# A change to a kernel

A Trainium2 kernel in Tile for eight cores. Each change is traced through the code before it is run; then its result is given, and at the end why.

## The inputs

From the reference program:

~~~python
kernel_name = 'mk_sandwich_d1_jaxref_r4_1d79c3'
_drawn_inputs = setup_float32
def setup_float32(seed: int=0):
    np.random.seed(seed)
    _w = jnp.asarray
    def _L0_attn_setup():
        import jax, jax.numpy as jnp
        import numpy as np
        B, S, D = (4, 512, 256)
        DK, DV = (256, 256)
        key = jax.random.key(0)
        ks = jax.random.split(key, 5)
        x = jax.random.normal(ks[0], (B, S, D), dtype=jnp.float32)
        scale = 1.0 / np.sqrt(D)
        Wq = jax.random.normal(ks[1], (D, DK), dtype=jnp.float32) * scale
        Wk = jax.random.normal(ks[2], (D, DK), dtype=jnp.float32) * scale
        Wv = jax.random.normal(ks[3], (D, DV), dtype=jnp.float32) * scale
        Wo = jax.random.normal(ks[4], (DV, DV), dtype=jnp.float32) * (1.0 / np.sqrt(DV))
        return {'x': x, 'Wq': Wq, 'Wk': Wk, 'Wv': Wv, 'Wo': Wo}
    _L0_attn_in = _L0_attn_setup()
    def _L0_ffn_setup():
        import jax, jax.numpy as jnp
        import numpy as np
        NUM_OPS, B, T, D = (8, 8, 128, 256)
        key = jax.random.key(0)
        k1, k2, k3, k4 = jax.random.split(key, 4)
        x = jax.random.normal(k1, (B, T, D), dtype=jnp.float32)
        W = jax.random.normal(k2, (NUM_OPS, D, D), dtype=jnp.float32) * 0.02
        b = jnp.zeros((NUM_OPS, D), dtype=jnp.float32)
        logits = 0.001 * jax.random.normal(k3, (NUM_OPS,), dtype=jnp.float32)
        u = jax.random.uniform(k4, (NUM_OPS,), dtype=jnp.float32, minval=1e-06, maxval=1.0 - 1e-06)
        return {'x': x, 'W': W, 'b': b, 'logits': logits, 'u': u}
    _L0_ffn_in = _L0_ffn_setup()
    _d = {'L0_attn_x': _L0_attn_in['x'], 'L0_attn_Wq': _L0_attn_in['Wq'], 'L0_attn_Wk': _L0_attn_in['Wk'], 'L0_attn_Wv': _L0_attn_in['Wv'], 'L0_attn_Wo': _L0_attn_in['Wo'], 'L0_ffn_W': _L0_ffn_in['W'], 'L0_ffn_b': _L0_ffn_in['b'], 'L0_ffn_logits': _L0_ffn_in['logits'], 'L0_ffn_u': _L0_ffn_in['u']}
    _x0 = _d['L0_attn_x']
    _d['L0_attn_x'] = jax.random.normal(jax.random.fold_in(jax.random.key(0), 1), (8, 1024, 256), dtype=_x0.dtype)
    del _x0
    return _d
def setup_float32(seed=0):
    import zlib
    import numpy as np
    out = dict(_drawn_inputs(seed))
    spreads = {'L0_ffn_b': (0.0, 0.1)}
    factors = {}
    for name, (base, spread) in spreads.items():
        noise = np.random.default_rng([zlib.crc32(name.encode()), seed]).standard_normal(out[name].shape)
        drawn = base * np.exp(spread * noise) if base else spread * noise
        out[name] = jnp.asarray(drawn.astype(out[name].dtype))
    for name, factor in factors.items():
        out[name] = (out[name] * factor).astype(out[name].dtype)
    return out
def setup_inputs():
    return {k: jnp.asarray(v).astype(jnp.bfloat16) for k, v in setup_float32(0).items()}
~~~

## The kernel

This version passes the check below.

~~~python
import ml_dtypes
import numpy as np
import concourse.bass as bass
from concourse import mybir
from concourse.libnrt import CoreAddress, get_dma_mask_from_physical, logical_to_physical_core_id
ALL = ("core_a", "core_b", "hbm")
F32 = mybir.dt.float32
BF = mybir.dt.bfloat16
AF = mybir.ActivationFunctionType
OP = mybir.AluOpType
AX = mybir.AxisListType
ENG = mybir.EngineType
EPS = 1e-5
NB = 8
BANKS = {'S': 3, 't': 2, 'u': 3}
VAR = 'COOOOOBB'
PLAN = """
bn_s 1; bn_s 0; w_tr 0 Wq; bn_a 1; bn_a 0; w_tr 1 Wk; w_cph 0 0 v; w_cph 0 1 s; bn_s 2; ln_l 0; w_cph 1 1 s
bn_s 3; w_tr 2 Wv; w_cph 1 0 s; bn_a 2; ln_e 0; c_sum wo 0 v; m_mm; w_cp 2 s; bn_a 3; h 1 v; c_sum wo 1 v
ln_l 1; h 0 v; ln_e 1; c_mean wo; m_cph 1 s; m_cph 0 v; h_tr 0; c_sub wo 0 p; pick 0; h 3 v; h_cp 0 s; b_mm 0
h 2 v; pick 1; c_sub wo 1 v; h_tr 1; pick 2; bn_s 4; b_sq; g_mm 0; h_cp 1 v; vo_mm; bn_a 4; g_cp 0 s; pick 3
bn_s 5; b_tot; g_mm 1; vo_cp s; b_th; pick 4; bn_a 5; pick 5; s_mm 0 0 0; g_cp 1 v; ln_l 2; fetch; v_mm 0
ln_e 2; s_exp 0 0; h 5 v; s_mm 1 2 1; v_cp 0 v; s_mm 1 0 0; s_exp 1 2; h 4 v; v_mm 1; bn_s 7; s_exp 1 0
mask 1; bn_s 6; h_tr 2; v_cp 1 s; bn_a 7; pv 0; h_cp 2 v; pv 1; sq 0 s; c_sum wf 0 v; pv 3; c_sum b 0 v
sq 1 s; r 0 p; bn_a 6; c_mean b; g_mm 2; c_sum wf 1 v; sq 3 s; c_sub b 0 v; r 1 p; c_mean wf; ln_l 3; x1 0
v_mm 2; g_cp 2 s; r 3 p; c_sub wf 1 v; pv 2; x1 1; ln_e 3; c_sub wf 0 p; v_cp 2 s; s_mm 2 4 1; x1 3; sq 2 s
x1_tr 0; h 6 v; s_mm 2 2 0; x1_cp 0 v; var1 3 s; r 2 p; h 7 v; wf_mm; var1 1 v; s_exp 2 4; x1_sq 0 p; x1_tr 3
r1l 3; x1 2; h_tr 3; wf_cp s; mask 2; s_mm 2 0 0; x1_cp 3 v; h_cp 3 v; r1 3; s_exp 2 2; mu2; z 3; var1 2 v
cv 0; z 0; s_exp 2 0; vm 0; x1_tr 2; y 3; g_mm 3; r1c 0; r1l 2; x1_cp 2 v; r1 0; pv 4; sqy 3 v; r1 2; r1l 1
y 0; r2 3 s; z 2; g_cp 3 v; sq 4 s; x1_tr 1; pv 5; sqy 0 s; r 4 p; oa 3; x1_cp 1 s; y 2; ob 3; r1 1
s_mm 3 0 0; r2 0 s; x1 4; sq 5 s; s_mm 3 4 0; oa 0; send 3 0; sqy 2 v; s_exp 3 0; r 5 p; x1_tr 4; var1 4 v
s_mm 3 2 0; r2 2 s; ob 0; s_exp 3 4; oa 2; z 1; x1 5; v_mm 3; s_exp 3 2; send 0 1; y 1; r1l 4; x1_tr 5; ob 2
s_mm 3 6 0; x1_cp 4 v; v_cp 3 s; x1_cp 5 v; sqy 1 v; r1 4; z 4; send 2 2; s_exp 3 6; z 5; y 4; r2 1 p
var1 5 s; pv 7; sqy 4 v; r1l 5; o 1; r2 4 s; r1 5; pv 6; send 1 3; oa 4; sq 7 s; y 5; ob 4; r 7 s; sqy 5 v
sq 6 s; send 4 4; x1 7; r2 5 s; r 6 p; x1_tr 7; var1 7 s; oa 5; x1 6; ob 5; x1_cp 7 s; r1l 7; zn 7; ok 0
sdc 7; send 5 5; var1 6 s; ok 1; rw 7; ok 2; sd 7 v; ok 3; r1l 6; ok 4; zb 7; x1_tr 6; ok 5; sqz 7; x1_cp 6 v
sdc 6; zn 6; r2 7 s; rw 6; sd 6 s; on 7; zb 6; send 7 6; sqz 6; r2 6 s; on 6; send 6 7
"""
R_MIN, R_MAX, LR_MIN = 1e-18, 1e18, 1e-6
SAFE = 87.0
SHIFT = 1.0 / 256
V_EXP = 37
SPLIT = 2
SEMS = ((0, 0), (1, 1), (2, 2), (3, 3), (4, 4), (5, 5), (6, 7), (8, 9))
S_OK, S_LOCAL, N_SEMS = 10, 11, 12
V_SCALE = 2.0 ** -V_EXP
def _eps_columns():
    total = 256 * EPS
    a = np.float32(np.sqrt(total) * 0.98).astype(ml_dtypes.bfloat16)
    b = np.float32(np.sqrt(total - float(a) ** 2)).astype(ml_dtypes.bfloat16)
    return float(a), float(b)
EC = _eps_columns()
def input_shard_spec():
    return {"L0_attn_x": (ALL, None, None)}
def kernel(tc, ins, outs):
    nc = tc.nc
    x, out = ins["L0_attn_x"], outs[0]
    with (
        tc.sbuf_pool(name="const", bufs=1) as cp,
        tc.psum_pool(name="ps_s", bufs=BANKS["S"]) as ps_s,
        tc.psum_pool(name="ps_t", bufs=BANKS["t"]) as ps_t,
        tc.psum_pool(name="ps_u", bufs=BANKS["u"]) as ps_u,
    ):
        def sb(shape, dtype, name):
            return cp.tile(shape, dtype, name=name)
        xv = x[0].rearrange("(i p) d -> p i d", p=128)
        x_sb = sb([128, NB, 258], BF, "x_sb")
        nc.vector.memset(x_sb[:, :, 256:257], 0.0)
        wsb = {n: sb([128, 2, 256], BF, n) for n in ("Wq", "Wk", "Wv", "Wo")}
        wv = {n: ins["L0_attn_" + n].rearrange("(c p) e -> p c e", p=128) for n in wsb}
        lu = sb([1, 2, 8], BF, "lu")
        order = [int(step.split()[1]) for step in PLAN.replace("\n", ";").split(";") if step.strip().startswith("send")]
        every = [None] * NB
        for pos, i in enumerate(order):
            m = 8 if SEMS[pos][0] == SEMS[pos][1] else 4
            every[i] = [sb([128, m, 256], BF, f"every{i}_{q}") for q in range(8 // m)]
        nc.scalar.preload_act_table_set("natural_log_exp_and_others")
        for n in ("x0", "Wq", "Wk", "x1", "Wv", "Wo", "x2", "x3"):
            if n[0] == "x":
                g = int(n[1])
                nc.sync.dma_start(out=x_sb[:, 2 * g:2 * g + 2, 0:256], in_=xv[:, 2 * g:2 * g + 2, :])
            else:
                nc.sync.dma_start(out=wsb[n][:], in_=wv[n])
        nc.sync.dma_start(out=lu[:, 0, :], in_=ins["L0_ffn_u"][None, :])
        nc.sync.dma_start(out=lu[:, 1, :], in_=ins["L0_ffn_logits"][None, :])
        warm = sb([128, 512], BF, "warm")
        nc.vector.memset(warm[:], 0.0)
        ident = sb([128, 128], BF, "ident")
        nc.gpsimd.memset(ident[:], 0.0)
        nc.gpsimd.affine_select(out=ident[:], in_=ident[:], compare_op=OP.not_equal, fill=1.0,
                                base=0, pattern=[[-1, 128]], channel_multiplier=1)
        neg = sb([128, 128], BF, "neg")
        nc.gpsimd.memset(neg[:], 0.0)
        nc.gpsimd.affine_select(out=neg[:], in_=neg[:], compare_op=OP.is_ge, fill=-1e30,
                                base=0, pattern=[[1, 128]], channel_multiplier=-1)
        cdiag = sb([128, 128], BF, "cdiag")
        coff = sb([128, 128], BF, "coff")
        nc.gpsimd.memset(cdiag[:], -1.0 / 256)
        nc.gpsimd.affine_select(out=cdiag[:], in_=cdiag[:], compare_op=OP.not_equal, fill=255.0 / 256,
                                base=0, pattern=[[-1, 128]], channel_multiplier=1)
        nc.gpsimd.memset(coff[:], -1.0 / 256)
        eps_t = sb([128, 1], F32, "eps_t")
        nc.vector.memset(eps_t[:], EPS)
        mh = sb([128, 1], F32, "mh")
        nc.vector.memset(mh[:], -0.5)
        v_sb = sb([128, NB, 258], BF, "v_sb")
        nc.vector.memset(v_sb[:, :, 256:257], EC[0] * V_SCALE)
        nc.vector.memset(v_sb[:, :, 257:258], EC[1] * V_SCALE)
        y_sb = sb([128, NB, 258], BF, "y_sb")
        nc.vector.memset(y_sb[:, :, 256:257], EC[0])
        nc.vector.memset(y_sb[:, :, 257:258], EC[1])
        wps = ps_s.tile([128, 512], F32, name="S")
        for _ in range(5):
            nc.tensor.matmul(wps[:], warm[:, 0:128], warm[:], start=True, stop=True)
        def evac(eng, dst, src, scale=None):
            if eng == "v":
                if scale is None:
                    nc.vector.tensor_copy(out=dst, in_=src)
                else:
                    nc.vector.tensor_scalar(out=dst, in0=src, scalar1=scale, scalar2=None, op0=OP.mult)
            elif scale is None:
                nc.scalar.copy(out=dst, in_=src)
            else:
                nc.scalar.activation(out=dst, in_=src, func=AF.Copy, scale=scale)
        back = sb([128, 1], F32, "back")
        nc.vector.memset(back[:], float(V_EXP * np.log(2)))
        def rsqrt(eng, dst, src, key, v_exp=0):
            if eng == "p":
                nc.gpsimd.tensor_tensor(out=dst, in0=src, in1=mh[:], op=OP.pow)
            else:
                lv = sb([128, src.shape[1]], F32, "lv" + key)
                nc.scalar.activation(out=lv[:], in_=src, func=AF.Ln, scale=4.0 ** v_exp)
                nc.scalar.activation(out=dst, in_=lv[:], func=AF.Exp, scale=-0.5, bias=back[:] if v_exp else 0.0)
        wT = sb([128, 3, 2, 256], BF, "wT")
        m_sb = sb([128, 2, 256], BF, "m_sb")
        woc = sb([128, 2, 256], BF, "woc")
        wvo = sb([128, 2, 256], BF, "wvo")
        hT = sb([128, 2, 1024], BF, "hT")
        gT = sb([128, 2, 1024], BF, "gT")
        mv = sb([128, NB, 2], F32, "mv")
        r0 = sb([128, NB], F32, "r0")
        wf_raw = sb([128, 2, 256], BF, "wf_raw")
        b_raw = sb([128, 1, 256], BF, "b_raw")
        wfc = sb([128, 2, 256], BF, "wfc")
        wf = sb([128, 2, 258], BF, "wf")
        nc.vector.memset(wf[:, :, 256:258], 0.0)
        bcb = sb([128, 1, 258], BF, "bcb")
        nc.vector.memset(bcb[:, :, 256:257], EC[0])
        nc.vector.memset(bcb[:, :, 257:258], EC[1])
        pT = [sb([128, 2 * g + 2, 256], BF, f"pT{g}") for g in range(4)]
        x1s = sb([128, NB, 258], BF, "x1s")
        col = {n: sb([128, NB], F32, "c_" + n) for n in ("ssq", "r", "sq1", "r1", "sq2", "r2")}
        T = {}
        C = {"wo": (woc, wsb["Wo"][:]), "wf": (wfc, wf_raw[:]), "b": (bcb, b_raw[:])}
        def at(n, i):
            return col[n][:, i:i + 1]
        def w_tr(j, n):
            T["w", j] = pt = ps_t.tile([128, 2, 256], BF, name="t")
            for kc in range(2):
                for dc in range(2):
                    nc.tensor.transpose(pt[:, kc, dc * 128:(dc + 1) * 128],
                                        wsb[n][:, dc, kc * 128:(kc + 1) * 128], ident[:])
        def w_cp(j, e):
            evac(e, wT[:, j], T["w", j][:])
        def w_cph(j, q, e):
            evac(e, wT[:, j, q, :], T["w", j][:, q, :])
        def m_mm():
            T["m"] = pm = ps_s.tile([128, 2, 256], F32, name="S")
            for dc in range(2):
                for kc in range(2):
                    nc.tensor.matmul(pm[:, dc, :], wT[:, 0, kc, dc * 128:(dc + 1) * 128], wT[:, 1, kc, :],
                                     start=kc == 0, stop=kc == 1)
        def m_cph(q, e):
            evac(e, m_sb[:, q, :], T["m"][:, q, :], 1.0 / 16)
        def m_cp(e):
            evac(e, m_sb[:], T["m"][:], 1.0 / 16)
        bsum = sb([128, 1], F32, "bsum")
        theta = sb([128, 1], F32, "theta")
        ones = sb([128, 128], BF, "ones")
        nc.vector.memset(ones[:], 1.0)
        ones_f = sb([128, 128], F32, "ones_f")
        nc.vector.memset(ones_f[:], 1.0)
        shift = sb([128, 128], BF, "shift")
        nc.gpsimd.memset(shift[:], 0.0)
        nc.gpsimd.affine_select(out=shift[:], in_=shift[:], compare_op=OP.not_equal, fill=-SHIFT,
                                base=0, pattern=[[-1, 128]], channel_multiplier=1)
        def b_mm(_):
            T["b"] = pm = ps_s.tile([128, 2, 256], F32, name="S")
            for dc in range(2):
                for kc in range(2):
                    nc.tensor.matmul(pm[:, dc, :], m_sb[:, kc, dc * 128:(dc + 1) * 128], m_sb[:, kc, :],
                                     start=kc == 0, stop=False)
                nc.tensor.matmul(pm[:, dc, dc * 128:(dc + 1) * 128], ident[:], shift[:], start=False, stop=True)
        def b_sq():
            jk = sb([128, 512], BF, "jb")
            nc.scalar.activation(out=jk[:], in_=T["b"][:].rearrange("p c e -> p (c e)"), func=AF.Square,
                                 accum_out=bsum[:])
        def b_tot():
            T["bt"] = t = ps_t.tile([128, 1], F32, name="t")
            nc.tensor.matmul(t[:], ones_f[:], bsum[:], start=True, stop=True)
        def b_th():
            nc.vector.tensor_scalar(out=theta[:], in0=T["bt"][:], scalar1=((SAFE / 256) ** 2 - SHIFT) ** 2, scalar2=None, op0=OP.is_le)
        cs = {n: sb([128, 2], F32, "cs" + n) for n in C}
        cm = {n: sb([128, 2], F32, "cm" + n) for n in C}
        def c_sum(key, c, e):
            jk = sb([128, 256], BF, f"jc{key}{c}")
            nc.vector.tensor_scalar(out=jk[:], in0=C[key][1][:, c, :], scalar1=1.0, scalar2=None, op0=OP.mult,
                                    op1=OP.add, accum_out=cs[key][:, c:c + 1])
        def c_mean(key):
            n = C[key][1].shape[1]
            nc.vector.tensor_scalar(out=cm[key][:, 0:n], in0=cs[key][:, 0:n], scalar1=1.0 / 256, scalar2=None, op0=OP.mult)
        def c_sub(key, c, e):
            eng = nc.vector if e == "v" else nc.gpsimd
            eng.tensor_scalar(out=C[key][0][:, c, 0:256], in0=C[key][1][:, c, :], scalar1=cm[key][:, c:c + 1],
                              scalar2=None, op0=OP.subtract)
        def vo_mm():
            T["vo"] = pm = ps_s.tile([128, 2, 256], F32, name="S")
            for dc in range(2):
                for kc in range(2):
                    nc.tensor.matmul(pm[:, dc, :], wT[:, 2, kc, dc * 128:(dc + 1) * 128], woc[:, kc, :],
                                     start=kc == 0, stop=kc == 1)
        def vo_cp(e):
            evac(e, wvo[:], T["vo"][:])
        def bn_s(i):
            T["st", i] = st = sb([128, 6], F32, f"st{i}")
            nc.vector.bn_stats(out=st[:], in_=x_sb[:, i, 0:256])
        def bn_a(i):
            nc.vector.bn_aggr(out=mv[:, i, :], in_=T["st", i][:])
        def ln_l(g):
            T["lv", g] = lv = sb([128, 2, 1], F32, f"lv{g}")
            nc.scalar.activation(out=lv[:], in_=mv[:, 2 * g:2 * g + 2, 1:2], func=AF.Ln, bias=eps_t[:], scale=1.0)
        def ln_e(g):
            nc.scalar.activation(out=r0[:, 2 * g:2 * g + 2, None], in_=T["lv", g][:], func=AF.Exp, scale=-0.5)
        def h(i, e):
            T["h", i] = t = sb([128, 256], BF, f"h{i}")
            eng = nc.vector if e == "v" else nc.gpsimd
            eng.tensor_scalar(out=t[:], in0=x_sb[:, i, 0:256], scalar1=mv[:, i, 0:1], scalar2=r0[:, i:i + 1],
                              op0=OP.subtract, op1=OP.mult)
        def h_tr(g):
            T["hT", g] = tp = ps_t.tile([128, 2, 256], BF, name="t")
            for j in range(2):
                for dc in range(2):
                    nc.tensor.transpose(tp[:, dc, j * 128:(j + 1) * 128],
                                        T["h", 2 * g + j][:, dc * 128:(dc + 1) * 128], ident[:])
        def h_cp(g, e):
            evac(e, hT[:, :, g * 256:(g + 1) * 256], T["hT", g][:])
        def g_mm(g):
            T["G", g] = pg = ps_s.tile([128, 2, 256], F32, name="S")
            for ec in range(2):
                for dc in range(2):
                    nc.tensor.matmul(pg[:, ec, :], m_sb[:, dc, ec * 128:(ec + 1) * 128],
                                     hT[:, dc, g * 256:(g + 1) * 256], start=dc == 0, stop=dc == 1)
        def g_cp(g, e):
            evac(e, gT[:, :, g * 256:(g + 1) * 256], T["G", g][:], theta[:] if g else None)
        def v_mm(g):
            T["V", g] = pv = ps_s.tile([128, 2, 256], F32, name="S")
            for j in range(2):
                i = 2 * g + j
                for dc in range(2):
                    nc.tensor.matmul(pv[:, j, :], hT[:, dc, i * 128:(i + 1) * 128], wvo[:, dc, :],
                                     start=dc == 0, stop=dc == 1)
        def v_cp(g, e):
            evac(e, v_sb[:, 2 * g:2 * g + 2, 0:256], T["V", g][:], V_SCALE)
        def s_mm(g, j, later):
            T["S", g, j] = S = ps_s.tile([128, 2, 256], F32, name="S")
            diag = j == 2 * g
            for a in range(2):
                lo = 128 * a if diag else 0
                for dc in range(2):
                    nc.tensor.matmul(S[:, a, lo:256], hT[:, dc, (j + a) * 128:(j + a + 1) * 128],
                                     gT[:, dc, g * 256 + lo:(g + 1) * 256], start=dc == 0, stop=dc == 1 and (bool(later) or not diag))
                if diag and not later:
                    nc.tensor.matmul(S[:, a, lo:lo + 128], ident[:], neg[:], start=False, stop=True)
        def s_exp(g, j):
            S, t = T["S", g, j], pT[g]
            sc = 1.0 if g else theta[:]
            if j == 2 * g:
                nc.scalar.activation(out=t[:, j, :], in_=S[:, 0, :], func=AF.Exp, scale=sc)
                nc.scalar.activation(out=t[:, j + 1, 128:256], in_=S[:, 1, 128:256], func=AF.Exp, scale=sc)
            else:
                nc.scalar.activation(out=t[:, j:j + 2, :], in_=S[:], func=AF.Exp, scale=sc)
        def mask(g):
            for a in range(2):
                d = pT[g][:, 2 * g + a, a * 128:(a + 1) * 128]
                nc.gpsimd.affine_select(out=d, in_=d, compare_op=OP.is_ge, fill=0.0, base=0,
                                        pattern=[[1, 128]], channel_multiplier=-1)
        musq = sb([128, NB, 1], F32, "musq")
        ebias = sb([128, NB, 1], F32, "ebias")
        def mu2():
            nc.gpsimd.tensor_tensor(out=musq[:], in0=mv[:, :, 0:1], in1=mv[:, :, 0:1], op=OP.mult)
            nc.gpsimd.tensor_scalar(out=ebias[:], in0=musq[:], scalar1=-1.0, scalar2=EPS, op0=OP.mult, op1=OP.add)
        def x1_sq(i, e):
            T["qT", i] = t = sb([128, 2, 128], BF, f"qT{i}")
            eng = nc.vector if e == "v" else nc.gpsimd
            eng.tensor_tensor(out=t[:], in0=T["xT", i][:], in1=T["xT", i][:], op=OP.mult)
        def cv(i):
            T["cv", i] = t = ps_t.tile([128, 1], F32, name="t")
            for dc in range(2):
                nc.tensor.matmul(t[:], T["qT", i][:, dc, :], ones[:, 0:1], start=dc == 0, stop=dc == 1)
        def vm(i):
            nc.vector.scalar_tensor_tensor(out=at("sq1", i), in0=T["cv", i][:], scalar=1.0 / 256, in1=musq[:, i, :],
                                           op0=OP.mult, op1=OP.max)
        def r1c(i):
            T["lb", i] = lv = sb([128, 1], F32, f"lb{i}")
            nc.scalar.activation(out=lv[:], in_=at("sq1", i), func=AF.Ln, bias=ebias[:, i, :], scale=1.0)
        gi = sb([1, 8], mybir.dt.uint32, "gi")
        pk = [sb([1, 8], F32, f"g{q}") for q in range(5)]
        def pick(q):
            g1, g2, g3, g4, g5 = (t[:] for t in pk)
            if q == 0:
                nc.scalar.activation(out=g1, in_=lu[:, 0, :], func=AF.Ln)
            elif q == 1:
                nc.vector.tensor_scalar(out=g2, in0=g1, scalar1=-1.0, scalar2=1e-19, op0=OP.mult, op1=OP.max)
            elif q == 2:
                nc.scalar.activation(out=g3, in_=g2, func=AF.Ln)
            elif q == 3:
                nc.vector.tensor_tensor(out=g4, in0=lu[:, 1, :], in1=g3, op=OP.subtract)
            elif q == 4:
                nc.vector.max(out=g5, in_=g4)
            else:
                nc.vector.max_index(out=gi[:], in_max=g5, in_values=g4)
        def fetch():
            idx = nc.sync.value_load(gi[0:1, 0:1], min_val=0, max_val=7)
            nc.sync.dma_start(out=wf_raw[:],
                              in_=ins["L0_ffn_W"][bass.ds(idx, 1), :, :].rearrange("o (c p) e -> p (o c) e", p=128))
            nc.sync.dma_start(out=b_raw[:, 0, :], in_=ins["L0_ffn_b"][bass.ds(idx, 1), :].broadcast_to([128, 256]))
        def wf_mm():
            T["wf"] = pw = ps_s.tile([128, 2, 256], F32, name="S")
            for dc in range(2):
                for kc in range(2):
                    nc.tensor.matmul(pw[:, dc, :], cdiag[:] if dc == kc else coff[:], wfc[:, kc, :],
                                     start=kc == 0, stop=kc == 1)
        def wf_cp(e):
            evac(e, wf[:, :, 0:256], T["wf"][:])
        def pv(i):
            g, a = divmod(i, 2)
            T["u", i] = u = ps_u.tile([128, 258], F32, name="u")
            for t in range(i + 1):
                nc.tensor.matmul(u[:], pT[g][:, t, a * 128:(a + 1) * 128], v_sb[:, t, :], start=t == 0, stop=t == i)
        def sq(i, e):
            jk = sb([128, 258], BF, f"jk{i}")
            nc.scalar.activation(out=jk[:], in_=T["u", i][:], func=AF.Square, scale=1.0 / 16, accum_out=at("ssq", i))
        def r(i, e):
            rsqrt(e, at("r", i), at("ssq", i), f"a{i}", V_EXP)
        def x1(i):
            nc.vector.scalar_tensor_tensor(out=x1s[:, i, 0:257], in0=T["u", i][:, 0:257], scalar=at("r", i),
                                           in1=x_sb[:, i, 0:257], op0=OP.mult, op1=OP.add)
        def x1_tr(i):
            T["x", i] = tp = ps_t.tile([128, 2, 128], BF, name="t")
            for dc in range(2):
                nc.tensor.transpose(tp[:, dc, :], x1s[:, i, dc * 128:(dc + 1) * 128], ident[:])
        def x1_cp(i, e):
            T["xT", i] = t = sb([128, 2, 128], BF, f"x1T{i}")
            evac(e, t[:], T["x", i][:])
        def var1(i, e):
            T["v1", i] = e
            if e == "v":
                st = sb([128, 6], F32, f"st1{i}")
                nc.vector.bn_stats(out=st[:], in_=x1s[:, i, 0:256])
                T["mv1", i] = m = sb([128, 2], F32, f"mv1{i}")
                nc.vector.bn_aggr(out=m[:], in_=st[:])
            else:
                jk = sb([128, 256], BF, f"jl{i}")
                nc.scalar.activation(out=jk[:], in_=x1s[:, i, 0:256], func=AF.Square, bias=mv[:, i, 0:1], scale=-1.0,
                                     accum_out=at("sq1", i))
        def r1l(i):
            T["lb", i] = lv = sb([128, 1], F32, f"lb{i}")
            if T["v1", i] == "v":
                nc.scalar.activation(out=lv[:], in_=T["mv1", i][:, 1:2], func=AF.Ln, bias=eps_t[:], scale=1.0)
            else:
                nc.scalar.activation(out=lv[:], in_=at("sq1", i), func=AF.Ln, bias=eps_t[:], scale=1.0 / 256)
        def r1(i):
            nc.scalar.activation(out=at("r1", i), in_=T["lb", i][:], func=AF.Exp, scale=-0.5)
        def r1p(i):
            if T["v1", i] == "v":
                src = T["mv1", i][:, 1:2]
            else:
                src = at("sq1", i)
                nc.gpsimd.tensor_scalar(out=src, in0=src, scalar1=1.0 / 256, scalar2=None, op0=OP.mult)
            if VAR[i] == "B":
                T["sdc", i] = t = sb([128, 1], BF, f"sdc{i}")
                nc.gpsimd.tensor_scalar(out=t[:], in0=src, scalar1=EPS, scalar2=0.5, op0=OP.add, op1=OP.pow)
            else:
                nc.gpsimd.tensor_scalar(out=at("r1", i), in0=src, scalar1=EPS, scalar2=-0.5, op0=OP.add, op1=OP.pow)
        def z(i):
            T["z", i] = t = ps_u.tile([128, 256], F32, name="u")
            for dc in range(2):
                nc.tensor.matmul(t[:], T["xT", i][:, dc, :], wf[:, dc, 0:256], start=dc == 0, stop=dc == 1)
        def y(i):
            nc.vector.scalar_tensor_tensor(out=y_sb[:, i, 0:256], in0=T["z", i][:], scalar=at("r1", i),
                                           in1=bcb[:, 0, 0:256], op0=OP.mult, op1=OP.add)
        def sdc(i):
            T["sdc", i] = t = sb([128, 1], BF, f"sdc{i}")
            nc.scalar.activation(out=t[:], in_=T["lb", i][:], func=AF.Exp, scale=0.5)
        def rw(i):
            T["rw", i] = t = ps_t.tile([1, 128], F32, name="t")
            nc.tensor.matmul(t[:], T["sdc", i][:], ident[:], start=True, stop=True)
        def sd(i, e):
            T["sd", i] = t = sb([1, 128], BF, f"sd{i}")
            evac(e, t[:], T["rw", i][:])
        def zn(i):
            T["z", i] = t = ps_u.tile([128, 258], F32, name="u")
            for dc in range(2):
                nc.tensor.matmul(t[:], T["xT", i][:, dc, :], wf[:, dc, :], start=dc == 0, stop=False)
        def zb(i):
            nc.tensor.matmul(T["z", i][:], T["sd", i][:], bcb[0:1, 0, :], start=False, stop=True)
        def sqz(i):
            jk = sb([128, 258], BF, f"jm{i}")
            nc.scalar.activation(out=jk[:], in_=T["z", i][:], func=AF.Square, scale=1.0 / 16, accum_out=at("sq2", i))
        def on(i):
            nc.vector.scalar_tensor_tensor(out=every[i][0][:, 0, :], in0=T["z", i][:, 0:256], scalar=at("r2", i),
                                           in1=x1s[:, i, 0:256], op0=OP.mult, op1=OP.add)
        def sqy(i, e):
            jk = sb([128, 258], BF, f"jm{i}")
            if e == "v":
                nc.vector.tensor_tensor_reduce(out=jk[:], in0=y_sb[:, i, :], in1=y_sb[:, i, :], op0=OP.mult, op1=OP.add,
                                               scale=1.0 / 256, scalar=0.0, accum_out=at("sq2", i))
                return
            nc.scalar.activation(out=jk[:], in_=y_sb[:, i, :], func=AF.Square, scale=1.0 / 16, accum_out=at("sq2", i))
        def r2(i, e):
            rsqrt(e, at("r2", i), at("sq2", i), f"c{i}")
        def oa(i):
            T["oa", i] = t = sb([128, 256], BF, f"oa{i}")
            nc.vector.tensor_scalar(out=t[:], in0=y_sb[:, i, 0:256], scalar1=at("r2", i), scalar2=None, op0=OP.mult)
        def ob(i):
            nc.gpsimd.tensor_tensor(out=every[i][0][:, 0, :], in0=T["oa", i][:], in1=x1s[:, i, 0:256], op=OP.add)
        def o(i):
            nc.vector.scalar_tensor_tensor(out=every[i][0][:, 0, :], in0=y_sb[:, i, 0:256], scalar=at("r2", i),
                                           in1=x1s[:, i, 0:256], op0=OP.mult, op1=OP.add)
        def send(i, pos):
            cc = T["cc"]
            sems = SEMS[pos]
            m = 8 // len(every[i])
            for arm in tc.SwitchCoreId([ENG.Pool, ENG.SP], n=128):
                rank = arm.logical % 8
                me = logical_to_physical_core_id(arm.logical, 0)
                if rank:
                    to = logical_to_physical_core_id(arm.logical - rank, 0)
                    peer = CoreAddress.from_physical(to)
                    cc.remote_dma(every[i][rank // m][:, rank % m, :], every[i][0][:, 0, :],
                                  remote_sem=cc.sems[sems[rank // 4]], pid=peer.pnc, routing_id=peer.rid,
                                  dma_engine_mask=get_dma_mask_from_physical(me, to), local_sem=cc.sems[S_LOCAL])
                    if pos == NB - 1:
                        cc.wait_inc(cc.sems[S_LOCAL], NB * get_dma_mask_from_physical(me, to).bit_count(),
                                    acquire_for_writing=[e[0][:, 0, :] for e in every], block_collective=True)
                    continue
                inc = [get_dma_mask_from_physical(logical_to_physical_core_id(arm.logical + q, 0), me).bit_count()
                       for q in range(8)]
                cc.wait_entry_barrier(synchronizes=[e[:] for e in every[i]])
                if pos < NB - 1 and SEMS[pos + 1] == sems:
                    continue
                done = [q for q in range(pos + 1) if SEMS[q] == sems]
                for q, e in enumerate(every[i]):
                    cc.wait_inc(cc.sems[sems[q]], len(done) * sum(inc[max(q * m, 1):(q + 1) * m]),
                                acquire=[every[order[p]][q][:] for p in done])
                    for p in done:
                        rows = slice(order[p] * 128, (order[p] + 1) * 128)
                        for c, d in [(0, 4), (4, 8)] if p < SPLIT else [(0, m)]:
                            nc.sync.dma_start(
                                out=out[q * m + c:q * m + d, rows, :].rearrange("r p f -> p r f"),
                                in_=every[order[p]][q][:, c:d, :])
        okt = [sb([128, NB, 1], F32, f"ok{q}") for q in range(3)]
        okc = sb([128, 1], F32, "okc")
        okb = sb([128, 1], BF, "okb")
        ok_mine = sb([128, 2], F32, "ok_mine")
        nc.vector.memset(ok_mine[:], 0.0)
        ok_all = sb([128, 8, 2], F32, "ok_all")
        def ok(q):
            if q == 0:
                nc.vector.tensor_scalar(out=okt[0][:], in0=col["r"][:, :, None], scalar1=R_MIN, scalar2=theta[:],
                                        op0=OP.is_ge, op1=OP.mult)
            elif q == 1:
                nc.vector.scalar_tensor_tensor(out=okt[1][:], in0=col["r"][:, :, None], scalar=R_MAX, in1=okt[0][:],
                                               op0=OP.is_le, op1=OP.mult)
            elif q == 2:
                nc.vector.scalar_tensor_tensor(out=okt[2][:], in0=x1s[:, :, 256:257], scalar=LR_MIN, in1=okt[1][:],
                                               op0=OP.is_ge, op1=OP.mult, accum_out=okc[:])
                nc.vector.tensor_copy(out=okb[:], in_=okc[:])
            elif q == 3:
                T["ok"] = t = ps_t.tile([128, 1], F32, name="t")
                nc.tensor.matmul(t[:], ones[:], okb[:], start=True, stop=True)
            elif q == 4:
                nc.vector.tensor_scalar(out=ok_mine[:, 0:1], in0=T["ok"][:], scalar1=float(128 * NB), scalar2=None,
                                        op0=OP.is_ge)
            else:
                inc = T["cc"].remote_dma_broadcast_einops(ok_all[:], ok_mine[:], remote_sem=T["cc"].sems[S_OK],
                                                          repeat="R p f -> S p R f")
                T["ok_inc"] = inc
        fns = {n: f for n, f in locals().items() if callable(f)}
        with tc.collective(replica_groups=[list(range(8))], shared_outs=[h_[:] for e in every for h_ in e] + [ok_all[:]],
                           sems=N_SEMS) as cc:
            T["cc"] = cc
            with tc.manual_schedule(engines={ENG.PE, ENG.Activation, ENG.DVE, ENG.Pool}):
                for step in PLAN.replace("\n", ";").split(";"):
                    if step.strip():
                        name, *args = step.split()
                        fns[name](*[int(q) if q.isdigit() else q for q in args])
                cc.wait_inc(cc.sems[S_OK], T["ok_inc"], acquire=[ok_all[:]])
        bad = sb([1, 1], F32, "bad")
        nc.vector.tensor_reduce(out=bad[:], in_=ok_all[0:1, :, 0:1].rearrange("p r f -> p (r f)"), axis=AX.X, op=OP.min)
        badi = sb([1, 1], mybir.dt.uint32, "badi")
        nc.vector.tensor_copy(out=badi[:], in_=bad[:])
        good = nc.values_load(badi[0:1, 0:1])
        with tc.If(good == 0):
            slow_path(tc, ins, out, cp, (ps_s, ps_t, ps_u),
                      dict(ident=ident, hT=hT, m_sb=m_sb, v_sb=v_sb, x_sb=x_sb, wf=wf, bcb=bcb, mv=mv, eps_t=eps_t, back=back))
def slow_path(tc, ins, out, cp, pools, c):
    nc = tc.nc
    ps_s, ps_t, ps_u = pools
    ident, hT, v_sb, x_sb = c["ident"], c["hT"], c["v_sb"], c["x_sb"]
    with tc.sbuf_pool(name="slow", bufs=1) as sp:
        neg = sp.tile([128, 128], BF, name="sneg")
        nc.gpsimd.memset(neg[:], 0.0)
        nc.gpsimd.affine_select(out=neg[:], in_=neg[:], compare_op=OP.is_ge, fill=-1e30,
                                base=0, pattern=[[-1, 128]], channel_multiplier=1)
        res = sp.tile([128, NB, 256], BF, name="sres")
        y = sp.tile([128, 258], BF, name="sy")
        nc.vector.memset(y[:, 256:257], EC[0])
        nc.vector.memset(y[:, 257:258], EC[1])
        P = sp.tile([128, 1024], BF, name="sP")
        PT = sp.tile([128, NB, 128], BF, name="sPT")
        jk = sp.tile([128, 258], BF, name="sjk")
        x1 = sp.tile([128, 256], BF, name="sx1")
        x1T = sp.tile([128, 2, 128], BF, name="sx1T")
        col = sp.tile([128, 16], F32, name="scol")
        def rsqrt(q, bias=0.0, scale=1.0, back=0.0):
            nc.scalar.activation(out=col[:, q:q + 1], in_=col[:, q:q + 1], func=AF.Ln, bias=bias, scale=scale)
            nc.scalar.activation(out=col[:, q:q + 1], in_=col[:, q:q + 1], func=AF.Exp, scale=-0.5, bias=back)
        gT = sp.tile([128, 2, 1024], BF, name="sgT")
        for g in range(4):
            pg = ps_s.tile([128, 2, 256], F32, name="S")
            for ec in range(2):
                for dc in range(2):
                    nc.tensor.matmul(pg[:, ec, :], c["m_sb"][:, dc, ec * 128:(ec + 1) * 128],
                                     hT[:, dc, g * 256:(g + 1) * 256], start=dc == 0, stop=dc == 1)
            nc.vector.tensor_copy(out=gT[:, :, g * 256:(g + 1) * 256], in_=pg[:])
        for i in range(NB):
            L = 128 * (i + 1)
            parts = []
            for c0 in range(0, L, 512):
                w = min(512, L - c0)
                last = c0 + w == L
                S = ps_s.tile([128, 512], F32, name="S")
                for dc in range(2):
                    nc.tensor.matmul(S[:, 0:w], gT[:, dc, i * 128:(i + 1) * 128], hT[:, dc, c0:c0 + w],
                                     start=dc == 0, stop=dc == 1 and not last)
                if last:
                    nc.tensor.matmul(S[:, w - 128:w], ident[:], neg[:], start=False, stop=True)
                parts.append((S, c0, w))
            for q, (S, c0, w) in enumerate(parts):
                nc.vector.tensor_reduce(out=col[:, q:q + 1], in_=S[:, 0:w], axis=AX.X, op=OP.max, negate=True)
            if len(parts) > 1:
                nc.vector.tensor_tensor(out=col[:, 0:1], in0=col[:, 0:1], in1=col[:, 1:2], op=OP.min)
            for S, c0, w in parts:
                nc.scalar.activation(out=P[:, c0:c0 + w], in_=S[:, 0:w], func=AF.Exp, bias=col[:, 0:1], scale=1.0)
            for t in range(i + 1):
                tp = ps_t.tile([128, 128], BF, name="t")
                nc.tensor.transpose(tp[:], P[:, t * 128:(t + 1) * 128], ident[:])
                nc.vector.tensor_copy(out=PT[:, t, :], in_=tp[:])
            u = ps_u.tile([128, 258], F32, name="u")
            for t in range(i + 1):
                nc.tensor.matmul(u[:], PT[:, t, :], v_sb[:, t, :], start=t == 0, stop=t == i)
            nc.scalar.activation(out=jk[:], in_=u[:], func=AF.Square, scale=1.0 / 16, accum_out=col[:, 2:3])
            rsqrt(2, scale=4.0 ** V_EXP, back=c["back"][:])
            nc.vector.scalar_tensor_tensor(out=x1[:], in0=u[:, 0:256], scalar=col[:, 2:3], in1=x_sb[:, i, 0:256],
                                           op0=OP.mult, op1=OP.add)
            nc.scalar.activation(out=jk[:, 0:256], in_=x1[:], func=AF.Square, bias=c["mv"][:, i, 0:1], scale=-1.0,
                                 accum_out=col[:, 3:4])
            rsqrt(3, bias=c["eps_t"][:], scale=1.0 / 256)
            z = ps_u.tile([128, 256], F32, name="u")
            for dc in range(2):
                tp = ps_t.tile([128, 128], BF, name="t")
                nc.tensor.transpose(tp[:], x1[:, dc * 128:(dc + 1) * 128], ident[:])
                nc.vector.tensor_copy(out=x1T[:, dc, :], in_=tp[:])
            for dc in range(2):
                nc.tensor.matmul(z[:], x1T[:, dc, :], c["wf"][:, dc, 0:256], start=dc == 0, stop=dc == 1)
            nc.vector.scalar_tensor_tensor(out=y[:, 0:256], in0=z[:], scalar=col[:, 3:4], in1=c["bcb"][:, 0, 0:256],
                                           op0=OP.mult, op1=OP.add)
            nc.scalar.activation(out=jk[:], in_=y[:], func=AF.Square, scale=1.0 / 16, accum_out=col[:, 4:5])
            rsqrt(4)
            nc.vector.scalar_tensor_tensor(out=res[:, i, :], in0=y[:, 0:256], scalar=col[:, 4:5], in1=x1[:],
                                           op0=OP.mult, op1=OP.add)
        every = sp.tile([128, 8, NB, 256], BF, name="severy")
        with tc.collective(replica_groups=[list(range(8))], shared_outs=[every[:]], sems=1) as cc:
            inc = cc.remote_dma_broadcast_einops(every[:].rearrange("p r i d -> p r (i d)"),
                                                 res[:].rearrange("p i d -> p (i d)"), remote_sem=cc.sems[0],
                                                 repeat="R p f -> S p R f")
            cc.wait_inc(cc.sems[0], inc, acquire=[every[:]])
        for r in range(8):
            nc.sync.dma_start(out=out[r].rearrange("(i p) d -> p i d", p=128), in_=every[:, r])
~~~

## The check

Each version is built for the chip and then run in the instruction-level simulator with its race detector on. The run must end, and the outputs must be finite and agree with the reference within bounds. A version can fail by a data race, a semaphore race, a deadlock, NaN or inf, wrong values, a read of memory that it has not written, or a refusal by the build. The simulator fills memory that was never written with NaN and refuses most reads of bytes that still belong to an earlier tile. Tile gives a tile its slot at its first write; tiles of one tag take their slots in the order in which the code first writes them, while other ready work may be reordered; a deadlock over slots is found when the kernel is built.

## Change 1, to the kernel above

~~~diff
--- before.py
+++ after.py
@@ -15,26 +15,26 @@
 BANKS = {'S': 3, 't': 2, 'u': 3}
 VAR = 'COOOOOBB'
 PLAN = """
-bn_s 1; bn_s 0; w_tr 0 Wq; bn_a 1; bn_a 0; w_tr 1 Wk; w_cph 0 0 v; w_cph 0 1 s; bn_s 2; ln_l 0; w_cph 1 1 s
-bn_s 3; w_tr 2 Wv; w_cph 1 0 s; bn_a 2; ln_e 0; c_sum wo 0 v; m_mm; w_cp 2 s; bn_a 3; h 1 v; c_sum wo 1 v
-ln_l 1; h 0 v; ln_e 1; c_mean wo; m_cph 1 s; m_cph 0 v; h_tr 0; c_sub wo 0 p; pick 0; h 3 v; h_cp 0 s; b_mm 0
-h 2 v; pick 1; c_sub wo 1 v; h_tr 1; pick 2; bn_s 4; b_sq; g_mm 0; h_cp 1 v; vo_mm; bn_a 4; g_cp 0 s; pick 3
-bn_s 5; b_tot; g_mm 1; vo_cp s; b_th; pick 4; bn_a 5; pick 5; s_mm 0 0 0; g_cp 1 v; ln_l 2; fetch; v_mm 0
-ln_e 2; s_exp 0 0; h 5 v; s_mm 1 2 1; v_cp 0 v; s_mm 1 0 0; s_exp 1 2; h 4 v; v_mm 1; bn_s 7; s_exp 1 0
-mask 1; bn_s 6; h_tr 2; v_cp 1 s; bn_a 7; pv 0; h_cp 2 v; pv 1; sq 0 s; c_sum wf 0 v; pv 3; c_sum b 0 v
-sq 1 s; r 0 p; bn_a 6; c_mean b; g_mm 2; c_sum wf 1 v; sq 3 s; c_sub b 0 v; r 1 p; c_mean wf; ln_l 3; x1 0
-v_mm 2; g_cp 2 s; r 3 p; c_sub wf 1 v; pv 2; x1 1; ln_e 3; c_sub wf 0 p; v_cp 2 s; s_mm 2 4 1; x1 3; sq 2 s
-x1_tr 0; h 6 v; s_mm 2 2 0; x1_cp 0 v; var1 3 s; r 2 p; h 7 v; wf_mm; var1 1 v; s_exp 2 4; x1_sq 0 p; x1_tr 3
-r1l 3; x1 2; h_tr 3; wf_cp s; mask 2; s_mm 2 0 0; x1_cp 3 v; h_cp 3 v; r1 3; s_exp 2 2; mu2; z 3; var1 2 v
-cv 0; z 0; s_exp 2 0; vm 0; x1_tr 2; y 3; g_mm 3; r1c 0; r1l 2; x1_cp 2 v; r1 0; pv 4; sqy 3 v; r1 2; r1l 1
-y 0; r2 3 s; z 2; g_cp 3 v; sq 4 s; x1_tr 1; pv 5; sqy 0 s; r 4 p; oa 3; x1_cp 1 s; y 2; ob 3; r1 1
-s_mm 3 0 0; r2 0 s; x1 4; sq 5 s; s_mm 3 4 0; oa 0; send 3 0; sqy 2 v; s_exp 3 0; r 5 p; x1_tr 4; var1 4 v
-s_mm 3 2 0; r2 2 s; ob 0; s_exp 3 4; oa 2; z 1; x1 5; v_mm 3; s_exp 3 2; send 0 1; y 1; r1l 4; x1_tr 5; ob 2
-s_mm 3 6 0; x1_cp 4 v; v_cp 3 s; x1_cp 5 v; sqy 1 v; r1 4; z 4; send 2 2; s_exp 3 6; z 5; y 4; r2 1 p
-var1 5 s; pv 7; sqy 4 v; r1l 5; o 1; r2 4 s; r1 5; pv 6; send 1 3; oa 4; sq 7 s; y 5; ob 4; r 7 s; sqy 5 v
-sq 6 s; send 4 4; x1 7; r2 5 s; r 6 p; x1_tr 7; var1 7 s; oa 5; x1 6; ob 5; x1_cp 7 s; r1l 7; zn 7; ok 0
-sdc 7; send 5 5; var1 6 s; ok 1; rw 7; ok 2; sd 7 v; ok 3; r1l 6; ok 4; zb 7; x1_tr 6; ok 5; sqz 7; x1_cp 6 v
-sdc 6; zn 6; r2 7 s; rw 6; sd 6 s; on 7; zb 6; send 7 6; sqz 6; r2 6 s; on 6; send 6 7
+bn_s 0; bn_s 1; w_tr 1 Wk; bn_a 0; bn_a 1; w_tr 0 Wq; w_cp 1 v; ln_l 0; bn_s 3; w_cp 0 s; bn_s 2; ln_e 0
+c_sum wo 1 v; m_mm; h 1 p; bn_a 2; bn_a 3; c_sum wo 0 v; ln_l 1; h 0 v; ln_e 1; c_mean wo; w_tr 2 Wv
+c_sub wo 0 v; h 3 p; m_cp s; h_tr 0; h 2 v; w_cp 2 v; pick 0; h_cp 0 s; b_mm 0; c_sub wo 1 v; pick 1; bn_s 5
+h_tr 1; pick 2; b_sq; g_mm 0; pick 3; h_cp 1 v; vo_mm; pick 4; bn_s 4; g_cp 0 s; b_tot; pick 5; g_mm 1; bn_a 5
+vo_cp s; b_th; fetch; bn_a 4; bn_s 6; s_mm 0 0 0; ln_l 2; g_cp 1 v; v_mm 0; ln_e 2; s_exp 0 0; h 4 v
+s_mm 1 2 1; h 5 v; v_cp 0 s; bn_a 6; v_mm 1; bn_s 7; s_exp 1 2; bn_a 7; pv 0; h_tr 2; v_cp 1 s; mu2
+s_mm 1 0 0; h_cp 2 v; mask 1; sq 0 s; c_sum wf 1 v; pv 1; s_exp 1 0; c_sum wf 0 v; r 0 p; g_mm 2; c_sum b 0 v
+c_mean wf; ln_l 3; c_mean b; c_sub wf 0 p; c_sub wf 1 v; pv 2; sq 1 s; c_sub b 0 v; x1 0; ln_e 3; v_mm 2
+sq 2 s; h 7 v; r 1 s; pv 3; h 6 v; r 2 p; g_cp 2 v; v_cp 2 s; wf_mm; sq 3 s; x1 2; h_tr 3; wf_cp s; x1_tr 0
+r 3 p; x1 1; s_mm 2 2 0; var1 2 s; h_cp 3 v; s_mm 2 4 1; x1_cp 0 v; s_exp 2 2; var1 1 v; x1_tr 2; x1_sq 0 p
+z 0; r1l 2; s_mm 2 0 0; x1_cp 2 v; s_exp 2 4; x1 3; r1 2; cv 0; r1l 1; z 2; mask 2; vm 0; s_exp 2 0; var1 3 v
+x1_tr 3; g_mm 3; r1c 0; y 2; r1l 3; pv 4; r1 0; x1_cp 3 v; g_cp 3 s; sqy 2 v; x1_tr 1; y 0; r1 3; v_mm 3
+r2 2 p; sq 4 s; x1_cp 1 s; sqy 0 v; z 3; r 4 p; v_cp 3 s; pv 5; oa 2; y 3; ob 2; r2 0 s; r1 1; sqy 3 v
+s_mm 3 2 0; sq 5 s; send 2 0; oa 0; x1 4; r2 3 s; s_mm 3 0 0; ob 0; s_exp 3 2; oa 3; z 1; var1 4 v; r 5 p
+s_exp 3 0; x1_tr 4; s_mm 3 6 1; x1_cp 4 v; send 0 1; r1l 4; x1 5; s_mm 3 4 0; s_exp 3 6; ob 3; y 1; x1_tr 5
+r1 4; s_exp 3 4; z 4; mask 3; x1_cp 5 v; y 4; z 5; sqy 1 s; send 3 2; pv 7; var1 5 s; sqy 4 v; r2 1 p; r1l 5
+r2 4 p; o 1; r1 5; pv 6; sq 7 s; y 5; send 1 3; oa 4; r 7 s; sqy 5 v; ob 4; sq 6 s; x1 7; r2 5 s; send 4 4
+var1 7 v; dm 2; x1_tr 7; r 6 s; x1_cp 7 s; oa 5; x1 6; r1l 7; ob 5; dm 2; zn 7; sdc 7; ok 0; var1 6 s; rw 7
+x1_tr 6; ok 1; sd 7 v; send 5 5; ok 2; x1_cp 6 v; zb 7; r1l 6; ok 3; sqz 7; zn 6; ok 4; ok 5; sdc 6; r2 7 s
+rw 6; sd 6 s; on 7; dm 1; zb 6; sqz 6; send 7 6; r2 6 s; on 6; send 6 7
 """
 R_MIN, R_MAX, LR_MIN = 1e-18, 1e18, 1e-6
 SAFE = 87.0
@@ -75,7 +75,7 @@
             m = 8 if SEMS[pos][0] == SEMS[pos][1] else 4
             every[i] = [sb([128, m, 256], BF, f"every{i}_{q}") for q in range(8 // m)]
         nc.scalar.preload_act_table_set("natural_log_exp_and_others")
-        for n in ("x0", "Wq", "Wk", "x1", "Wv", "Wo", "x2", "x3"):
+        for n in ("x0", "Wk", "Wq", "x1", "Wo", "Wv", "x3", "x2"):
             if n[0] == "x":
                 g = int(n[1])
                 nc.sync.dma_start(out=x_sb[:, 2 * g:2 * g + 2, 0:256], in_=xv[:, 2 * g:2 * g + 2, :])
@@ -112,6 +112,11 @@
         wps = ps_s.tile([128, 512], F32, name="S")
         for _ in range(5):
             nc.tensor.matmul(wps[:], warm[:, 0:128], warm[:], start=True, stop=True)
+        def dm(n):
+            if "dm" not in T:
+                T["dm"] = ps_s.tile([128, 512], F32, name="S")
+            for _ in range(n):
+                nc.tensor.matmul(T["dm"][:], warm[:, 0:128], warm[:], start=True, stop=True)
         def evac(eng, dst, src, scale=None):
             if eng == "v":
                 if scale is None:
@@ -204,11 +209,13 @@
         cm = {n: sb([128, 2], F32, "cm" + n) for n in C}
         def c_sum(key, c, e):
             jk = sb([128, 256], BF, f"jc{key}{c}")
-            nc.vector.tensor_scalar(out=jk[:], in0=C[key][1][:, c, :], scalar1=1.0, scalar2=None, op0=OP.mult,
-                                    op1=OP.add, accum_out=cs[key][:, c:c + 1])
-        def c_mean(key):
+            eng = nc.vector if e == "v" else nc.gpsimd
+            eng.tensor_scalar(out=jk[:], in0=C[key][1][:, c, :], scalar1=1.0, scalar2=None, op0=OP.mult,
+                              op1=OP.add, accum_out=cs[key][:, c:c + 1])
+        def c_mean(key, e="v"):
             n = C[key][1].shape[1]
-            nc.vector.tensor_scalar(out=cm[key][:, 0:n], in0=cs[key][:, 0:n], scalar1=1.0 / 256, scalar2=None, op0=OP.mult)
+            eng = nc.vector if e == "v" else nc.gpsimd
+            eng.tensor_scalar(out=cm[key][:, 0:n], in0=cs[key][:, 0:n], scalar1=1.0 / 256, scalar2=None, op0=OP.mult)
         def c_sub(key, c, e):
             eng = nc.vector if e == "v" else nc.gpsimd
             eng.tensor_scalar(out=C[key][0][:, c, 0:256], in0=C[key][1][:, c, :], scalar1=cm[key][:, c:c + 1],
~~~

### Trace

1. The hunks in order.
 - `PLAN`: a new order of the same steps, with some engine letters changed. `w_cp`/`m_cp` replace the halves, and `h 1`, `h 3`, `r2 2` and `r2 4` move to Pool. `r 1` moves to ScalarE, `s_mm 3 6` takes `later=1`, and `mask 3` and `dm` are new. It touches pools S (3), t (2) and u (3), and the send order.
 - Loads: `Wk` before `Wq`, `Wo` before `Wv`, `x3` before `x2`.
 - `dm(n)`: a new S tile written by matmuls on `warm`.
 - `c_sum`, `c_mean`: an engine switch.

2. Loads. Each target (`x_sb[:, 2 * g:2 * g + 2, 0:256]`, `wsb[n]`) is still written once, by name. The parse `int(n[1])` works for "x3". Column 256 of `x_sb` comes from its own memset. This closes at once.

3. S slots: does any first write wait on a reader that comes later in the plan? The S tiles in order are: 1 wps, 2 m, 3 b, 4 G0, 5 vo, 6 G1, 7 S00, 8 V0, 9 S12, 10 V1, 11 S10, 12 G2, 13 V2, 14 wf, 15 S22, 16 S24, 17 S20, 18 G3, 19 V3, 20 S32, 21 S30, 22 S36, 23 S34, 24 dm. It is enough that, for every tile n, the readers of n-3 stand earlier.
 - Counted so, 5 needs `m_cp s`, 6 `b_sq`, 7 `g_cp 0`, 8 `vo_cp`, 9 `g_cp 1`, 10 `s_exp 0 0`, 11 `v_cp 0`, 12 `s_exp 1 2`, 13 `v_cp 1`. All stand earlier.
 - Counted so, 14 needs `s_exp 1 0`, 15 `g_cp 2 v`, 16 `v_cp 2 s`, 17 `wf_cp`, 18 `s_exp 2 2`, 19 `s_exp 2 4`, 20 `s_exp 2 0`, 21 `g_cp 3`, 22 `v_cp 3`, 23 `s_exp 3 2`, 24 `s_exp 3 0`. All stand earlier.

4. t slots (two). Order: Wk, Wq, Wv, hT0, hT1, bt, hT2, hT3, x0, x2, cv0, x3, x1, x4, x5, x7, rw7, x6, ok, rw6.
 - Counted the same way with n-2, Wv needs `w_cp 1`, hT0 `w_cp 0`, hT1 `w_cp 2 v`, bt `h_cp 0`, hT2 `h_cp 1`, hT3 `b_th`, x0 `h_cp 2`.
 - x2 needs `h_cp 3 v`, which is in the same plan line before `x1_tr 2`. cv0 needs `x1_cp 0`, x3 `x1_cp 2`, x1 `vm 0`, x4 `x1_cp 3`, x5 `x1_cp 1`, x7 `x1_cp 4`, rw7 `x1_cp 5`.
 - x6 needs `x1_cp 7`; ok needs `sd 7 v`, two steps after `x1_tr 6`; rw6 needs `x1_cp 6`. All stand earlier.

5. u slots (three). Order: u0, u1, u2, u3, z0, z2, u4, z3, u5, z1, z4, z5, u7, u6, zn7, zn6.
 - u3 needs `x1 0`, z0 `x1 2`, z2 `x1 1`, u4 `x1 3`, z3 `y 2`, u5 `y 0`, z1 `y 3`, z4 `x1 4`, z5 `x1 5`, u7 `y 1`, u6 `y 4`, zn7 `y 5`, zn6 `x1 7`. Each precedes, as does the matching `sq`.
 - Every slot wait therefore points backwards in the plan, so these queues cannot form a cycle.

6. Data order at the front. `m_mm` reads `wT` 0 and 1 after `w_cp 1 v` and `w_cp 0 s`. `ln_l 1` follows `bn_a 2; bn_a 3`. `h 1 p` follows `ln_e 0`, and `h 3 p` follows `ln_e 1`. `b_mm` and `g_mm` follow `m_cp s`, which writes both halves of `m_sb` with 1/16. `vo_mm` follows both `c_sub wo` and `w_cp 2`. `ln_l 2` follows `bn_a 5` and `bn_a 4`. `s_exp 0 0` and `g_cp 1 v` follow `b_th`.

7. Is `mu2`, moved forward, early? It reads `mv[:, :, 0:1]` over all eight blocks. The `bn_a` order is 0,1,2,3,5,4,6,7, and `bn_a 7` stands in the same plan line ahead of `mu2`. No unwritten column is read, and `vm 0` and `r1c 0` come later.

8. Attention. `pv 2` and `pv 3` follow `s_exp 1 2`, `mask 1`, `s_exp 1 0` and `v_cp 1`. `pv 4` follows `mask 2; vm 0; s_exp 2 0` and `v_cp 2`.
 For `s_mm 3 6 1`, the stop flag is `dc == 1 and (bool(later) or not diag)`, true at dc=1, and no `neg` matmul follows. `s_exp 3 6` writes row 6 whole and row 7 columns 128:256. `mask 3` selects `[6, 0:128]` and `[7, 128:256]`, exactly the causal diagonal blocks. It precedes `pv 7` and `pv 6`, and those read nothing of row 7 columns 0:128. Could the unmasked exponent overflow? The `theta` test with `SAFE = 87.0` bounds scores, and exp(87) is about 6e37, finite in bf16.

9. Zero regions. The Trainium skill says that a `first_mm` matmul clears the has_written bits of the whole bank on its quadrants. `s_mm` finishes group a=0 before a=1 starts, so nothing still accumulating is cleared. `zn 7` stays open until `zb 7`, with `rw 7` and `x1_tr 6` between. These are in t banks, a different pool, and z holds its own u bank.

10. `dm`. The name `T` is assigned before any call, and `fns` picks `dm` up as a callable local. `warm` is memset once. The tile is one bank, [128,512] fp32, like `wps`, which also has no reader. All its writes are TensorE in program order with start and stop set. The later `dm 2` and `dm 1` reuse `T["dm"]`. No S tile follows it on the main path, so nothing reclaims its slot underneath them. The slow path's S tiles come after its last write.

11. Norm tail. `r1l 2` takes the `s` branch (`var1 2 s`), and `r1l 1` and `r1l 3` the `v` branch, matching the stored letter. `r1l 7` reads `T["mv1", 7]` from `var1 7 v`, and `sdc 7` reads its `lb`. `r 1 s` uses `4.0 ** v_exp` with `back`, giving the same scale as the Pool form: Exp(-0.5·ln(2^74·s) + 37·ln 2) = s^-0.5. `r2 2 p` follows `sqy 2 v`, and `r2 4 p` follows `sqy 4 v`.
 `ok 0` needs all of `col["r"]`; the last is `r 6 s`, earlier in that line. `ok 2` needs `x1s[:, :, 256:257]`; the last is `x1 6`, earlier.

12. Pool operands. `h`, `x1_sq`, `ob`, `r` and `r2` take SBUF tiles only; the Trainium skill bars GPSIMD from PSUM. `x1_sq 0 p` reads the copied `x1T0`, not the PSUM tile. Every `c_sum` in the plan is still `v`, so the Pool accumulator branch never runs.

13. Sends. `order` becomes [2,0,3,1,4,5,7,6], and the second arguments run 0 to 7 in that sequence. Blocks 7 and 6 keep positions 6 and 7, so their `every` tiles have m=4 with semaphores (6,7) and (8,9), and the row slices use `order[p]`. Producers precede: `ob 2`, `ob 0`, `ob 3`, `o 1`, `ob 4`, `ob 5`, `on 7`, `on 6`. `ok 5` still falls between `send 5 5` and `send 7 6`. Wait counts do not depend on block number, so no semaphore total shifts.

14. SBUF growth is only small statistic tiles, with some `jl` scratch exchanged for others. Names such as `st17`, `mv17` and `lva1` do not collide with `st1` or `lv1`.

15. Weighing. No fault was found. The riskiest new access is the unmasked diagonal of block group 3, closed by `mask 3` standing between `s_exp 3 6` and `pv 7`. Next are the two-slot t waits, all pointing backwards. The forecast is a pass.

Verdict before the run: it passes the check (chance of passing: 93 in 100).

### Result

The version passed the check.

## Why change 1 passed

A near version read memory that it had not written, or went out of bounds:

~~~text
concourse.bass_interp.WorkerFailure: Worker process crashed during simulation: 1 (exit code 1), 2 (exit code 1), 3 (exit code 1), 4 (exit code 1), 5 (exit code 1), 6 (exit code 1), 7 (exit code 1), 8 (exit code 1)
Worker 1 raised RuntimeError: Attempt to read data for sbuf tensor musq_215 (id: 67) accessed memory that's uninitialized
(The other workers' errors are in this exception's `raised`, and on stderr.)
~~~

From that version to this one (the hunks that bear on the fault; one other is left out):

~~~diff
--- before.py
+++ after.py
@@ -16,24 +16,24 @@
 VAR = 'COOOOOBB'
 PLAN = """
-bn_s 0; bn_s 1; w_tr 1 Wk; bn_a 0; bn_a 1; w_tr 0 Wq; w_cp 1 s; bn_s 3; w_cp 0 s; bn_s 2; bn_a 3; ln_l 0
-c_sum wo 0 v; m_mm; bn_a 2; c_sum wo 1 v; ln_e 0; ln_l 1; h 0 v; ln_e 1; c_mean wo; h 1 v; w_tr 2 Wv
-c_sub wo 0 p; m_cp s; h 2 v; h_tr 0; w_cp 2 v; pick 0; h_cp 0 s; h 3 v; b_mm 0; c_sub wo 1 p; pick 1; bn_s 4
-pick 2; h_tr 1; b_sq; pick 3; g_mm 0; bn_a 4; h_cp 1 v; vo_mm; pick 4; bn_s 5; g_cp 0 s; b_tot; pick 5; g_mm 1
-vo_cp s; b_th; fetch; bn_a 5; bn_s 6; s_mm 0 0 0; ln_l 2; g_cp 1 v; v_mm 0; ln_e 2; s_exp 0 0; h 4 v
-s_mm 1 2 1; bn_a 6; bn_s 7; v_cp 0 s; s_mm 1 0 0; h 5 v; s_exp 1 2; bn_a 7; h_tr 2; s_exp 1 0; pv 0; mask 1
-h_cp 2 v; v_mm 1; sq 0 s; c_sum wf 0 v; g_mm 2; c_sum wf 1 v; v_cp 1 s; c_sum b 0 v; r 0 p; c_mean wf; pv 1
-c_mean b; c_sub wf 1 v; ln_l 3; c_sub wf 0 p; pv 3; g_cp 2 v; ln_e 3; sq 1 s; v_mm 2; sq 3 s; x1 0; r 1 s
-s_mm 2 0 0; h 6 v; r 3 p; h 7 v; v_cp 2 s; x1 1; pv 2; c_sub b 0 p; s_exp 2 0; x1 3; x1_tr 0; wf_mm; x1_cp 0 v
-sq 2 s; var1 3 v; x1_tr 3; x1_sq 0 p; wf_cp s; s_mm 2 4 1; x1_cp 3 v; s_mm 2 2 0; r1l 3; r 2 p; var1 1 v
-s_exp 2 4; cv 0; z 3; r1 3; vm 0; s_exp 2 2; x1 2; mask 2; z 0; h_tr 3; y 3; r1c 0; mu2; x1_tr 2; r1l 1; pv 4
-h_cp 3 v; r1 0; sqy 3 s; y 0; r1 1; v_mm 3; r2 3 p; sq 4 s; var1 2 v; sqy 0 s; g_mm 3; r 4 p; x1_cp 2 v; oa 3
-r1l 2; v_cp 3 v; pv 5; r2 0 s; ob 3; r1 2; g_cp 3 s; oa 0; x1 4; z 2; send 3 0; sq 5 s; x1_tr 1; ob 0; y 2
-s_mm 3 2 0; x1_cp 1 s; var1 4 v; sqy 2 s; x1_tr 4; r 5 p; z 1; x1_cp 4 v; s_mm 3 4 0; s_exp 3 2; r2 2 p; y 1
-r1l 4; s_mm 3 0 0; x1 5; send 0 1; s_exp 3 4; oa 2; s_mm 3 6 0; r1 4; var1 5 v; s_exp 3 0; ob 2; z 4; sqy 1 v
-s_exp 3 6; x1_tr 5; send 2 2; y 4; r1l 5; pv 7; r2 1 s; sqy 4 v; x1_cp 5 s; o 1; r2 4 s; z 5; r1 5; send 1 3
-sq 7 s; oa 4; pv 6; y 5; ob 4; r 7 s; sqy 5 s; send 4 4; x1 7; sq 6 s; r2 5 p; var1 7 v; dm 1; x1_tr 7; r 6 s
-oa 5; r1l 7; x1 6; ob 5; sdc 7; x1_cp 7 s; dm 3; rw 7; ok 0; var1 6 s; sd 7 v; zn 7; send 5 5; ok 1; x1_tr 6
-ok 2; zb 7; r1l 6; x1_cp 6 v; ok 3; sqz 7; ok 4; zn 6; ok 5; sdc 6; r2 7 s; rw 6; sd 6 s; on 7; dm 1; zb 6
-sqz 6; send 7 6; r2 6 s; on 6; send 6 7
+bn_s 0; bn_s 1; w_tr 1 Wk; bn_a 0; bn_a 1; w_tr 0 Wq; w_cp 1 v; ln_l 0; bn_s 3; w_cp 0 s; bn_s 2; ln_e 0
+c_sum wo 1 v; m_mm; h 1 p; bn_a 2; bn_a 3; c_sum wo 0 v; ln_l 1; h 0 v; ln_e 1; c_mean wo; w_tr 2 Wv
+c_sub wo 0 v; h 3 p; m_cp s; h_tr 0; h 2 v; w_cp 2 v; pick 0; h_cp 0 s; b_mm 0; c_sub wo 1 v; pick 1; bn_s 5
+h_tr 1; pick 2; b_sq; g_mm 0; pick 3; h_cp 1 v; vo_mm; pick 4; bn_s 4; g_cp 0 s; b_tot; pick 5; g_mm 1; bn_a 5
+vo_cp s; b_th; fetch; bn_a 4; bn_s 6; s_mm 0 0 0; ln_l 2; g_cp 1 v; v_mm 0; ln_e 2; s_exp 0 0; h 4 v
+s_mm 1 2 1; h 5 v; v_cp 0 s; bn_a 6; v_mm 1; bn_s 7; s_exp 1 2; bn_a 7; pv 0; h_tr 2; v_cp 1 s; mu2
+s_mm 1 0 0; h_cp 2 v; mask 1; sq 0 s; c_sum wf 1 v; pv 1; s_exp 1 0; c_sum wf 0 v; r 0 p; g_mm 2; c_sum b 0 v
+c_mean wf; ln_l 3; c_mean b; c_sub wf 0 p; c_sub wf 1 v; pv 2; sq 1 s; c_sub b 0 v; x1 0; ln_e 3; v_mm 2
+sq 2 s; h 7 v; r 1 s; pv 3; h 6 v; r 2 p; g_cp 2 v; v_cp 2 s; wf_mm; sq 3 s; x1 2; h_tr 3; wf_cp s; x1_tr 0
+r 3 p; x1 1; s_mm 2 2 0; var1 2 s; h_cp 3 v; s_mm 2 4 1; x1_cp 0 v; s_exp 2 2; var1 1 v; x1_tr 2; x1_sq 0 p
+z 0; r1l 2; s_mm 2 0 0; x1_cp 2 v; s_exp 2 4; x1 3; r1 2; cv 0; r1l 1; z 2; mask 2; vm 0; s_exp 2 0; var1 3 v
+x1_tr 3; g_mm 3; r1c 0; y 2; r1l 3; pv 4; r1 0; x1_cp 3 v; g_cp 3 s; sqy 2 v; x1_tr 1; y 0; r1 3; v_mm 3
+r2 2 p; sq 4 s; x1_cp 1 s; sqy 0 v; z 3; r 4 p; v_cp 3 s; pv 5; oa 2; y 3; ob 2; r2 0 s; r1 1; sqy 3 v
+s_mm 3 2 0; sq 5 s; send 2 0; oa 0; x1 4; r2 3 s; s_mm 3 0 0; ob 0; s_exp 3 2; oa 3; z 1; var1 4 v; r 5 p
+s_exp 3 0; x1_tr 4; s_mm 3 6 1; x1_cp 4 v; send 0 1; r1l 4; x1 5; s_mm 3 4 0; s_exp 3 6; ob 3; y 1; x1_tr 5
+r1 4; s_exp 3 4; z 4; mask 3; x1_cp 5 v; y 4; z 5; sqy 1 s; send 3 2; pv 7; var1 5 s; sqy 4 v; r2 1 p; r1l 5
+r2 4 p; o 1; r1 5; pv 6; sq 7 s; y 5; send 1 3; oa 4; r 7 s; sqy 5 v; ob 4; sq 6 s; x1 7; r2 5 s; send 4 4
+var1 7 v; dm 2; x1_tr 7; r 6 s; x1_cp 7 s; oa 5; x1 6; r1l 7; ob 5; dm 2; zn 7; sdc 7; ok 0; var1 6 s; rw 7
+x1_tr 6; ok 1; sd 7 v; send 5 5; ok 2; x1_cp 6 v; zb 7; r1l 6; ok 3; sqz 7; zn 6; ok 4; ok 5; sdc 6; r2 7 s
+rw 6; sd 6 s; on 7; dm 1; zb 6; sqz 6; send 7 6; r2 6 s; on 6; send 6 7
 """
 R_MIN, R_MAX, LR_MIN = 1e-18, 1e18, 1e-6
~~~

`vm 0` could most easily have broken. It reads `in1=musq[:, i, :]`, and the only writer of `musq` is `mu2`, which also writes the `ebias` that `r1c` reads. Here `mu2` ends the plan line holding `bn_a 7; pv 0; h_tr 2; v_cp 1 s`. `vm 0` and `r1c 0` come several plan lines later, so `musq` and `ebias` are both written first. `mu2` itself reads all eight columns of `mv[:, :, 0:1]`, and `bn_a` has run for 0, 1, 2, 3, 5, 4, 6, 7 by then.

The near version's plan had `cv 0; z 3; r1 3; vm 0; s_exp 2 2; x1 2; mask 2; z 0; h_tr 3; y 3; r1c 0; mu2`. Both readers preceded the writer in code order, so Tile had no earlier write to make them wait on. The message names `musq_215` as uninitialized, which fits `vm 0`; `r1c 0` on `ebias` was a second such read, not reached.

The deciding rule comes from the code and the message: a plan step must be emitted after the step that writes what it reads. The two plans differ in many other steps, and one hunk is not printed; the message names only `musq`, so nothing shown ties those differences to the fault.

On a chip. No chip run of this version is shown, and a pass in the simulator leaves that open.

The trace in hindsight. Step 7 decided it: it asked whether the moved `mu2` came too early for `mv`, and noted that "`vm 0` and `r1c 0` come later", which is precisely the order the near version broke. The slot recount over 24 S, 20 t and 16 u tiles agrees with the plan. Step 15 ranked `mask 3` as riskiest, although the near version failed at the `mu2` order. The pass settles, in the simulator, the slot waits, the new diagonal mask of group 3, the reused `dm` tile and the reordered sends.

To carry over. When a plan of named steps is reordered, find for each step that fills a shared tile every step that reads it, here `mu2` before `vm` and `r1c`, and check that the writer also follows all of its own inputs.
